# A change to a kernel

A Trainium2 kernel in raw Bass for eight cores. Each change is traced through the code before it is run; then its result is given, and at the end why.

## The inputs

From the reference program:

~~~python
kernel_name = 'mk_macaron_d1_jaxref_1024_a3c2a1'
def setup_inputs(seed: int = 0):
    np.random.seed(seed)
    _w = jnp.asarray
    def _L0_attn_setup():
        import jax, jax.numpy as jnp
        import numpy as np
        import math
        N_HEADS, D_HEAD, D_MODEL = (16, 64, 1024)
        B, S = (4, 2048)
        NEG_MASK = -100000.0
        key = jax.random.key(seed)
        ks = jax.random.split(key, 9)
        bound = math.sqrt(6.0 / (D_MODEL + D_HEAD))
        def w(k):
            return jax.random.uniform(k, (N_HEADS, D_MODEL, D_HEAD), jnp.float32, -bound, bound)
        return {'x': jax.random.normal(ks[0], (B, S, D_MODEL), jnp.float32), 'Q_w': w(ks[1]), 'Q_b': jnp.zeros((N_HEADS, D_HEAD), jnp.float32), 'K_w': w(ks[2]), 'K_b': jnp.zeros((N_HEADS, D_HEAD), jnp.float32), 'V_w': w(ks[3]), 'V_b': jnp.zeros((N_HEADS, D_HEAD), jnp.float32), 'O_w': jax.random.uniform(ks[4], (N_HEADS, D_HEAD, D_MODEL), jnp.float32, -bound, bound), 'O_b': jnp.zeros((D_MODEL,), jnp.float32)}
    _L0_attn_in = _L0_attn_setup()
    def _L0_ffn_setup():
        import jax, jax.numpy as jnp
        import numpy as np
        D_MODEL, D_FF, RANK = (1024, 4096, 256)
        B, S = (4, 4096)
        key = jax.random.key(seed)
        ks = jax.random.split(key, 7)
        return {'x': jax.random.normal(ks[0], (B, S, D_MODEL), dtype=jnp.float32), 'U1': jax.random.normal(ks[1], (D_MODEL, RANK), dtype=jnp.float32) * 0.02, 'V1': jax.random.normal(ks[2], (RANK, D_FF), dtype=jnp.float32) * 0.02, 'b1': jnp.zeros((D_FF,), dtype=jnp.float32), 'U2': jax.random.normal(ks[3], (D_FF, RANK), dtype=jnp.float32) * 0.02, 'V2': jax.random.normal(ks[4], (RANK, D_MODEL), dtype=jnp.float32) * 0.02, 'b2': jnp.zeros((D_MODEL,), dtype=jnp.float32)}
    _L0_ffn_in = _L0_ffn_setup()
    _d = {
        "L0_attn_x": _L0_attn_in["x"],
        "L0_attn_Q_w": _L0_attn_in["Q_w"],
        "L0_attn_Q_b": _L0_attn_in["Q_b"],
        "L0_attn_K_w": _L0_attn_in["K_w"],
        "L0_attn_K_b": _L0_attn_in["K_b"],
        "L0_attn_V_w": _L0_attn_in["V_w"],
        "L0_attn_V_b": _L0_attn_in["V_b"],
        "L0_attn_O_w": _L0_attn_in["O_w"],
        "L0_attn_O_b": _L0_attn_in["O_b"],
        "L0_ffn_U1": _L0_ffn_in["U1"],
        "L0_ffn_V1": _L0_ffn_in["V1"],
        "L0_ffn_b1": _L0_ffn_in["b1"],
        "L0_ffn_U2": _L0_ffn_in["U2"],
        "L0_ffn_V2": _L0_ffn_in["V2"],
        "L0_ffn_b2": _L0_ffn_in["b2"],
    }
    _x0 = _d["L0_attn_x"]
    _d["L0_attn_x"] = jax.random.normal(jax.random.fold_in(jax.random.key(seed), 1), (8, 2048, 1024), dtype=_x0.dtype)
    del _x0
    return _d
~~~

## The kernel

This version passes the check below. Parts that the changes do not touch are left out, as marked.

~~~python
import collections
import itertools
import numpy as np
import ml_dtypes
import concourse.bass as bass
import concourse.mybir as mybir
from concourse.bass_utils import run_bass_kernel_spmd
F32 = mybir.dt.float32
BF16 = mybir.dt.bfloat16
AF = mybir.ActivationFunctionType
OP = mybir.AluOpType
AX = mybir.AxisListType
S = 2048
D = 1024
NM = D // 128
NP = 8
RK = 256
DF = 4096
NF = DF // 128
TC = 512
NCH = S // TC
EPS = 1e-5
KB = 1024
C_B1, C_B2, C_QB, C_KB, C_OB, NCOL = 0, 32, 40, 48, 56, 64
class Queue:
    def __init__(self, nc, name):
        self.sem = nc.alloc_semaphore("q_" + name)
        self.name = name
        self.n = 0
        self.items = []
        self.passed = {}
    def need(self, *tokens):
        for t in tokens:
            if t is None:
                continue
            if isinstance(t, list):
                self.need(*t)
                continue
            sem, val = t
            if self.passed.get(id(sem), 0) >= val:
                continue
            self.passed[id(sem)] = val
            self.items.append(lambda e, sem=sem, val=val: e.wait_ge(sem, val))
    def do(self, fn):
        self.n += 1
        self.items.append(lambda e, fn=fn: fn(e).then_inc(self.sem, 1))
        return (self.sem, self.n)
    def run(self, fn):
        self.items.append(fn)
    def drained(self):
        return (self.sem, self.n)
    def play(self, e):
        for f in self.items:
            f(e)
class Landing:
    def __init__(self, nc, name):
        self.sem = nc.alloc_semaphore("d_" + name)
        self.n = 0
    def load(self, q, out, src):
        self.n += 16
        q.items.append(lambda e, out=out, src=src: e.dma_start(out, src).then_inc(self.sem, 16))
        return (self.sem, self.n)
def build_nc(debug=()):
    nc = bass.Bass("TRN2", target_bir_lowering=False, dynamic_dma_scratch_size=2048)
    def dram(name, shape, dt=F32, kind="ExternalInput"):
        return nc.dram_tensor(name, shape, dt, kind=kind).ap()
# ... lines 67 to 76 left out
    d_vb = dram("vb", [1, D])
    d_cb = dram("cbf", [128, 4, 128], BF16)
    d_cf = dram("cf", [128, 2, 128])
    d_of = dram("of", [128, 128])
# ... lines 81 to 87 left out
    PE, ACT, DVE, POOL, SP = (Queue(nc, n) for n in ("pe", "act", "dve", "pool", "sp"))
    pos = [2176]
    def region(size):
        o = pos[0]
        pos[0] += size
        assert pos[0] <= 229344, pos[0]
        return o
    def at(name, shape, dt, off):
        return nc.alloc_sbuf_tensor_at(name, [128] + shape, dt, offset=off)
    R_X, R_YB, R_AT = region(64 * KB), region(32 * KB), region(32 * KB)
    R_V, R_QK, R_PT, R_W = region(24 * KB), region(24 * KB), region(8 * KB), region(16 * KB)
    R_SQ, R_RS, R_VAR = region(8 * KB), region(4 * KB), region(4 * KB)
    R_C = region(5 * KB)
    x = at("x", [NCH, NM, TC], F32, R_X)
    yb = at("yb", [NCH, NM, TC], BF16, R_YB)
    attn = at("attn", [NCH, NP, TC], BF16, R_AT)
    sq = at("sq", [NM, TC], BF16, R_SQ)
    rstd = at("rstd", [2, TC], F32, R_RS)
    var = at("var", [2, TC], F32, R_VAR)
    cbf = at("cb", [4, 128], BF16, R_C)
    sel = at("cfs", [2, 128], F32, R_C + KB)
    cols = at("cols", [NCOL], F32, R_C + 2 * KB)
    small = at("small", [40], F32, R_C + 2 * KB + 256)
    onef = at("onef", [128], F32, R_C + 2 * KB + 448)
    small2 = at("small2", [16], F32, R_C + 2 * KB + 960)
    vbr = at("vbr", [512], F32, R_C + 3 * KB)
    ones = cbf[:, 0, :]
    blk2 = cbf[:, 1, :]
    mask = cbf[:, 2:4, :]
    epsc = small[:, 0:1]
    b2h = small[:, 1:9]
    nmax = small[:, 9:17]
    ucol = small[:, 17:21]
    nbias = small[:, 21:25]
    b2c = small[:, 26:34]
    mb2 = small[:, 34:35]
    rmc = small[:, 35:37]
    nb0 = small2[:, 0:8]
    uc0 = small2[:, 8:12]
    km0 = small2[:, 12:16]
    ps = nc.alloc_psum_tensor("ps", [128, 8, 512], F32)
    bank_free = {b: None for b in range(8)}
    ld_cb, ld_cf, ld_of, ld_cols, ld_vb = (Landing(nc, n) for n in ("cb", "cf", "of", "cols", "vb"))
    t_cb = ld_cb.load(SP, cbf[:, :, :], d_cb)
    ld_x = [[Landing(nc, f"x{c}{i}") for i in range(4)] for c in range(NCH)]
    t_x = [[None] * 4 for _ in range(NCH)]
    def load_x(c, i):
        t_x[c][i] = ld_x[c][i].load(SP, x[:, c, 2 * i:2 * i + 2, :], d_x[c, :, 2 * i:2 * i + 2, :])
    t_eps = POOL.do(lambda e: e.memset(epsc, EPS))
    def ln_cast(c, i, xb, x_ready, free=None, q=DVE):
        q.need(x_ready, free)
        return q.do(lambda e: e.tensor_copy(xb[:, 2 * i:2 * i + 2, :], x[:, c, 2 * i:2 * i + 2, :]))
    def ln_square(q, i, src, ready, free, buf):
        o, a = buf[:, 2 * i:2 * i + 2, :], src[:, 2 * i:2 * i + 2, :]
        q.need(ready, free)
        if q is ACT:
            return q.do(lambda e: e.activation(o, a, AF.Square))
        return q.do(lambda e: e.tensor_tensor(o, a, a, OP.mult))
    def ln_sum(b, tiles, ready):
        PE.need(bank_free[b])
        t = None
        for m in range(NM):
            PE.need(ready[m // 2])
            f = lambda e, m=m: e.matmul(ps[:, b, :], ones, tiles[:, m, :], start=(m == 0), stop=(m == NM - 1))
            if m < NM - 1:
                PE.run(f)
            else:
                t = PE.do(f)
        return t
    def ln_var(slot, b1, t1, b2, t2, free):
        return ln_var2(slot, b2, t2, ln_var1(slot, b1, t1, free))
    def ln_var1(slot, b1, t1, free):
        ACT.need(t1, free)
        bank_free[b1] = ACT.do(lambda e: e.activation(rstd[:, slot, :], ps[:, b1, :], AF.Square))
        return bank_free[b1]
    def ln_var2(slot, b2, t2, t_sq):
        DVE.need(t_sq, t2)
        bank_free[b2] = DVE.do(lambda e: e.tensor_tensor(var[:, slot, :], ps[:, b2, :], rstd[:, slot, :], OP.subtract))
        return bank_free[b2]
    def ln_rstd(lo, hi, ready):
        ACT.need(ready, t_eps)
        t = ACT.do(lambda e: e.activation(var[:, lo:hi, :], var[:, lo:hi, :], AF.Ln, bias=epsc))
        ACT.need(t)
        return ACT.do(lambda e: e.activation(rstd[:, lo:hi, :], var[:, lo:hi, :], AF.Exp, scale=-0.5))
    def u1_half(F, c, m, b, xb, ready):
        PE.need(bank_free[b], ready, F["t_u1"])
        t = None
        for k in range(NM):
            f = lambda e, k=k: e.matmul(ps[:, b, :], F["u1"][:, k, 128 * m:128 * (m + 1)], xb[:, k, :],
                                        start=(k == 0), stop=(k == NM - 1))
            if k < NM - 1:
                PE.run(f)
            else:
                t = PE.do(f)
        return t
    def u1_evict_half(F, c, m, b, tok, t_rstd):
        DVE.need(tok, t_rstd, F["pb_free"][c % 2])
        t = DVE.do(lambda e: e.tensor_tensor(F["pb"][:, c % 2, m, :], ps[:, b, :], rstd[:, 0, :], OP.mult))
        bank_free[b] = t
        F["t_pb"].setdefault(c, []).append(t)
        F["rstd0_free"] = t
    def u1_chunk(F, c, banks, xb, ready):
        return [u1_half(F, c, m, banks[m], xb, ready) for m in range(2)]
    def u1_evict(F, c, banks, toks, t_rstd):
        for m in range(2):
            u1_evict_half(F, c, m, banks[m], toks[m], t_rstd)
    def ffn_v1(F, g):
        c, fc = divmod(g, NF)
        b = g % 3
        PE.need(F["t_pb"][c], F["t_v1"][fc // 4], F["t_gelu"].get(g - 3), bank_free[b])
        bank_free[b] = None
        PE.run(lambda e: e.matmul(ps[:, b, :], F["v1"][:, fc // 4, 0, 128 * (fc % 4):128 * (fc % 4 + 1)],
                                  F["pb"][:, c % 2, 0, :], start=True, stop=False))
        t = PE.do(lambda e: e.matmul(ps[:, b, :], F["v1"][:, fc // 4, 1, 128 * (fc % 4):128 * (fc % 4 + 1)],
                                     F["pb"][:, c % 2, 1, :], start=False, stop=True))
        if fc == NF - 1:
            F["pb_free"][c % 2] = t
        ACT.need(t, F["t_u2"].get(g - 4), t_cols)
        F["t_gelu"][g] = ACT.do(lambda e: e.activation(
            F["hb"][:, g % 4, :], ps[:, b, :], AF.Gelu_apprx_tanh, bias=cols[:, C_B1 + fc:C_B1 + fc + 1]))
    def ffn_u2(F, g):
        c, fc = divmod(g, NF)
        PE.need(F["t_gelu"][g], F["t_u2w"][fc // 4])
        t = None
        for m in range(2):
            if fc == 0:
                PE.need(bank_free[3 + m])
            f = lambda e, m=m: e.matmul(ps[:, 3 + m, :], F["u2"][:, fc, 128 * m:128 * (m + 1)],
                                        F["hb"][:, g % 4, :], start=(fc == 0), stop=(fc == NF - 1))
            if m == 0:
                PE.run(f)
            else:
                t = PE.do(f)
        F["t_u2"][g] = t
        if fc == NF - 1:
            DVE.need(t, F["qm_free"][c % 2])
            t0 = DVE.do(lambda e: e.tensor_scalar(F["qm"][:, c % 2, 0, :], ps[:, 3, :], 0.5, None, OP.mult))
            ACT.need(t, F["qm_free"][c % 2])
            t1 = ACT.do(lambda e: e.activation(F["qm"][:, c % 2, 1, :], ps[:, 4, :], AF.Copy, scale=0.5))
            bank_free[3], bank_free[4] = t0, t1
            F["t_qm"][c] = [t0, t1]
    def ffn_v2(F, c, m, b):
        PE.need(F["t_qm"][c], F["t_v2"], bank_free[b])
        PE.run(lambda e: e.matmul(ps[:, b, :], F["v2"][:, 0, 128 * m:128 * (m + 1)], F["qm"][:, c % 2, 0, :],
                                  start=True, stop=False))
        t = PE.do(lambda e: e.matmul(ps[:, b, :], F["v2"][:, 1, 128 * m:128 * (m + 1)], F["qm"][:, c % 2, 1, :],
                                     start=False, stop=True))
        if m == NM - 1:
            F["qm_free"][c % 2] = t
        DVE.need(t, F["t_b2"], F["t_xin"][c, m])
        t = DVE.do(lambda e: e.scalar_tensor_tensor(
            x[:, c, m, :], ps[:, b, :], F["b2"][:, m:m + 1], x[:, c, m, :], OP.add, OP.add))
        bank_free[b] = t
        return t
    def new_ffn(**kw):
        F = dict(t_pb={}, t_gelu={}, t_u2={}, t_qm={}, pb_free=[None, None], qm_free=[None, None],
                 rstd0_free=None, t_xin={})
        F.update(kw)
        return F
    u1b = at("u1b", [NM, RK], BF16, R_PT)
    v2b = at("v2b", [2, D], BF16, R_V + 16 * KB)
    v1b = at("v1b", [8, 2, 512], BF16, R_AT)
    u2b = at("u2b", [NF, RK], BF16, R_AT + 16 * KB)
    NST = 6
    stg = at("stg", [NST, 1024], F32, R_V)
    hb = at("hb", [4, TC], BF16, R_QK)
    pb = at("pb", [2, 2, TC], BF16, R_QK + 4 * KB)
    qm = at("qm", [2, 2, TC], BF16, R_QK + 8 * KB)
    mu01 = at("mu01", [2, TC], F32, R_QK + 20 * KB)
    mu23 = at("mu23", [2, TC], F32, R_V + 20 * KB)
    mu = [mu01[:, 0, :], mu01[:, 1, :], mu23[:, 0, :], mu23[:, 1, :]]
    v2r = at("v2r", [2, D], BF16, R_W)
    rmb = at("rmb", [2, 128], BF16, R_V + 15 * KB)
    ld_st = [Landing(nc, f"st{i}") for i in range(NST)]
    st_free = [None] * NST
    st_n = [0]
    def stage(src):
        i = st_n[0] % NST
        st_n[0] += 1
        SP.need(st_free[i])
        return i, ld_st[i].load(SP, stg[:, i, :], src)
    u1_st = [stage(d_u1[i].rearrange("p c r -> p (c r)")) for i in range(2)]
    for i in range(4):
        load_x(0, i)
    t_cols = ld_cols.load(SP, cols[:, :], d_cols)
    t_of = ld_of.load(SP, onef[:, :], d_of)
    F1 = new_ffn(b2=b2c, u1=u1b, v1=v1b, u2=u2b, v2=v2b, hb=hb, pb=pb, qm=qm, t_v1=[None] * 8, t_u2w=[None] * 8)
    w_in = {}
    def load_v1u2(j):
        w_in["v1", j] = stage(d_v1[j].rearrange("p a f -> p (a f)"))
        w_in["u2", j] = stage(d_u2[j].rearrange("p c r -> p (c r)"))
    def cast_v1u2(j):
        i, t = w_in["v1", j]
        DVE.need(t)
        st_free[i] = F1["t_v1"][j] = DVE.do(lambda e, i=i: e.tensor_copy(
            v1b[:, j].rearrange("p a f -> p (a f)"), stg[:, i, :]))
        i, t = w_in["u2", j]
        POOL.need(t)
        st_free[i] = F1["t_u2w"][j] = POOL.do(lambda e, i=i: e.tensor_copy(
            u2b[:, 4 * j:4 * j + 4, :].rearrange("p c r -> p (c r)"), stg[:, i, :]))
    def load_v2():
        for r in range(2):
            w_in["v2", r] = stage(d_v2[r])
    def center_v2():
        F1["t_v2"], F1["t_v2r"] = [], []
        for r in range(2):
            i, t_ld = w_in["v2", r]
            POOL.need(t_ld)
            F1["t_v2r"].append(POOL.do(lambda e, i=i, r=r: e.tensor_copy(v2r[:, r, :], stg[:, i, :])))
            DVE.need(t_ld)
            t = DVE.do(lambda e, i=i, r=r: e.tensor_reduce(rmc[:, r:r + 1], stg[:, i, :], AX.X, OP.add))
            DVE.need(t)
            t = DVE.do(lambda e, r=r: e.tensor_scalar(rmc[:, r:r + 1], rmc[:, r:r + 1], 1.0 / D, None, OP.mult))
            DVE.need(t, st_free[3], st_free[4])
            t = DVE.do(lambda e, i=i, r=r: e.tensor_scalar(
                v2b[:, r, :], stg[:, i, :], rmc[:, r:r + 1], None, OP.subtract))
            F1["t_v2"].append(t)
            st_free[i] = [t, F1["t_v2r"][r]]
            t = DVE.do(lambda e, r=r: e.tensor_copy(rmb[:, r, :], rmc[:, r:r + 1].broadcast_to([128, 128])))
            F1["t_v2"].append(t)
    def center_b2():
        DVE.need(t_b2h)
        t = DVE.do(lambda e: e.tensor_reduce(small[:, 37:38], b2h, AX.X, OP.add))
        PE.need(t, t_of, bank_free[6])
        t = PE.do(lambda e: e.matmul(ps[:, 6, 0:1], onef[:, :], small[:, 37:38], start=True, stop=True))
        DVE.need(t)
        t = DVE.do(lambda e: e.tensor_copy(mb2, ps[:, 6, 0:1]))
        bank_free[6] = t
        DVE.need(t)
        F1["t_b2"] = DVE.do(lambda e: e.tensor_scalar(b2c, b2h, mb2, None, OP.subtract))
    u1_cast = []
    for i in range(2):
        DVE.need(u1_st[i][1])
        u1_cast.append(DVE.do(lambda e, i=i: e.tensor_copy(
            u1b[:, 4 * i:4 * i + 4, :].rearrange("p c r -> p (c r)"), stg[:, u1_st[i][0], :])))
    PE.need(t_cb)
    for k in range(NM):
        PE.need(u1_cast[k // 4])
        f = lambda e, k=k: e.matmul(ps[:, 0, 0:RK], ones, u1b[:, k, :], start=(k == 0), stop=(k == NM - 1))
        if k < NM - 1:
            PE.run(f)
        else:
            t_cs = PE.do(f)
    ACT.need(t_eps)
    ACT.do(lambda e: e.activation(small[:, 25:26], epsc, AF.Ln))
    xb0 = yb[:, 0]
    cast0 = [ln_cast(0, 0, xb0, t_x[0][0])]
    DVE.need(t_cs)
    F1["t_u1"] = []
    for i in range(2):
        t = DVE.do(lambda e, i=i: e.tensor_tensor(
            u1b[:, 4 * i:4 * i + 4, :], stg[:, u1_st[i][0], :].rearrange("p (c r) -> p c r", c=4),
            ps[:, 0:1, 0:RK].broadcast_to([128, 4, RK]), OP.subtract))
        F1["t_u1"].append(t)
        st_free[u1_st[i][0]] = t
    bank_free[0] = t
    cast0 += [ln_cast(0, i, xb0, t_x[0][i]) for i in range(1, 4)]
    sq0 = [ln_square(ACT, i, xb0, cast0[i], None, sq) for i in range(4)]
    def pair_mm(b, lhs, tiles, i, ready):
        PE.need(ready)
        t = None
        for k in (2 * i, 2 * i + 1):
            f = lambda e, k=k: e.matmul(ps[:, b, :], lhs(k), tiles[:, k, :], start=(k == 0), stop=(k == NM - 1))
            if k < NM - 1:
                PE.run(f)
            else:
                t = PE.do(f)
        return t
    tk = [None, None]
    for i in range(4):
        t1 = pair_mm(5, lambda k: ones, xb0, i, cast0[i])
        if i == 3:
            t2 = pair_mm(6, lambda k: ones, sq, i, sq0[i])
        for m in range(2):
            tk[m] = pair_mm((7, 3)[m], lambda k, m=m: u1b[:, k, 128 * m:128 * (m + 1)], xb0, i, F1["t_u1"])
        if i < 3:
            pair_mm(6, lambda k: ones, sq, i, sq0[i])
    sq_free = t2
    t_r = ln_rstd(0, 1, ln_var(0, 5, t1, 6, t2, None))
    t_mu = {}
    ld_mu = [Landing(nc, f"mu{i}") for i in range(NCH)]
    def keep_mean(c, b, tok):
        DVE.need(tok, st_free[5] if c >= 2 else None)
        t_mu[c] = DVE.do(lambda e: e.tensor_copy(mu[c], ps[:, b, :]))
        bank_free[b] = [bank_free[b], t_mu[c]]
    L = {"sqf": sq_free, ("c", 0): cast0}
    keep_mean(0, 5, t1)
    ACT.do(lambda e: e.activation(small[:, 25:26], epsc, AF.Gelu_apprx_tanh))
    for j in range(3):
        load_v1u2(j)
    cast_v1u2(0)
    u1_evict(F1, 0, (7, 3), tk, t_r)
    load_v1u2(3)
    for i in range(2):
        load_x(1, i)
    DVE.need(t_cols)
    t_b2h = DVE.do(lambda e: e.tensor_scalar(b2h, cols[:, C_B2:C_B2 + 8], 0.5, None, OP.mult))
    t_yb = [None] * NCH
    sq1 = at("sq1", [NM, TC], BF16, R_W + 8 * KB)
    def ln1_prep(c, i):
        t = ln_cast(c, i, yb[:, c], t_x[c][i])
        L.setdefault(("c", c), []).append(t)
        L.setdefault(("s", c), []).append(ln_square(DVE, i, yb[:, c], t, L.get("sq1f"), sq1))
    def ln1_stat(c, b1, b2):
        a = ln_sum(b1, yb[:, c], L["c", c])
        b = ln_sum(b2, sq1, L["s", c])
        L["sq1f"] = b
        L["v", c] = ln_var(0, b1, a, b2, b, F1["rstd0_free"])
        keep_mean(c, b1, a)
    def x_center(c, m):
        DVE.need(t_mu[c], L["c", c][m // 2])
        F1["t_xin"][c, m] = DVE.do(lambda e: e.tensor_tensor(
            x[:, c, m, :], x[:, c, m, :], mu[c], OP.subtract))
    def mean_out(c, b):
        PE.need(F1["t_qm"][c], F1["t_v2"], bank_free[b])
        PE.run(lambda e: e.matmul(ps[:, b, :], rmb[:, 0, :], qm[:, c % 2, 0, :], start=True, stop=False))
        t = PE.do(lambda e: e.matmul(ps[:, b, :], rmb[:, 1, :], qm[:, c % 2, 1, :], start=False, stop=True))
        F1["qm_free"][c % 2] = t
        DVE.need(t, F1["t_b2"], [F1["t_xin"][c, m] for m in range(NM)])
        t = DVE.do(lambda e: e.scalar_tensor_tensor(
            mu[c][0:1], ps[0:1, b, :], mb2[0:1, :], mu[c][0:1], OP.add, OP.add))
        bank_free[b] = t
        SP.need(t)
        L["mud", c] = ld_mu[c].load(SP, s_mu[c:c + 1, :], mu[c][0:1])
    def ln2_tile(c, m, b):
        t = ffn_v2(F1, c, m, b)
        if m % 2:
            def square():
                L.setdefault(("s2", c), []).append(ln_square(ACT, m // 2, x[:, c], t, L["sqf"], sq))
            if c == NCH - 1:
                soon(1500, square)
            else:
                square()
    def ln2_stat(c, b):
        L["sqf"] = t = ln_sum(b, sq, L["s2", c])
        DVE.need(t, L.get("rstd1_free"))
        bank_free[b] = L["v2", c] = DVE.do(lambda e: e.tensor_copy(var[:, 1, :], ps[:, b, :]))
    def ln2_scale(c, m, q=DVE, slot=1):
        q.need(L["r2", c], L["u1", c])
        t = q.do(lambda e: e.tensor_tensor(yb[:, c, m, :], x[:, c, m, :], rstd[:, slot, :], OP.mult))
        L.setdefault(("y", c), []).append(t)
        if m == NM - 1:
            t_yb[c] = L["y", c]
            if slot == 1:
                L["rstd1_free"] = L["y", c]
    def f1_break(c, banks):
        lo = 0 if c + 1 < NCH else 1
        hi = 2 if c >= 1 else 1
        t = ln_rstd(lo, hi, [L.get(("v", c + 1)), L.get(("v2", c - 1))])
        if c >= 1:
            L["r2", c - 1] = t
        if c + 1 < NCH:
            tk = u1_chunk(F1, c + 1, banks, yb[:, c + 1], None)
            L["u1", c + 1] = tk
            u1_evict(F1, c + 1, banks, tk, t)
    L["u1", 0] = tk
    extra = {}
    def put(c, s, fn, *args):
        extra.setdefault(NF * c + s, []).append(lambda: fn(*args))
    for j in range(1, 8):
        put(0, 4 * j - 3, cast_v1u2, j)
    put(0, 1, load_v1u2, 4)
    put(0, 1, load_x, 1, 2)
    put(0, 5, load_v1u2, 5)
    put(0, 5, load_x, 1, 3)
    put(0, 9, load_v1u2, 6)
    put(0, 13, load_v1u2, 7)
    put(0, 17, load_v2)
    for i in range(4):
        put(0, 18 + i, load_x, 2, i)
        put(1, 5 + i, load_x, 3, i)
    for i, s in enumerate((18, 20, 23, 26)):
        put(0, s, ln1_prep, 1, i)
    put(0, 28, ln1_stat, 1, 5, 6)
    put(0, 29, f1_break, 0, (7, 5))
    put(0, 3, center_b2)
    put(0, 31, center_v2)
    for m in range(NM):
        put(0, 4 + 3 * m, x_center, 0, m)
        for c in range(1, NCH):
            put(c, (0, 1, 2, 5, 8, 11, 20, 21)[m] if c > 1 else (4, 7, 10, 13, 16, 19, 20, 21)[m], x_center, c, m)
    for c in range(1, NCH):
        for m in range(8):
            put(c, (3 if c > 1 else 5) + (3 * m) // 2, ln2_tile, c - 1, m, (7, 5, 6)[m % 3])
        put(c, 15 if c > 1 else 17, mean_out, c - 1, 6)
        put(c, 17 if c > 1 else 18, ln2_stat, c - 1, 7)
        if c + 1 < NCH:
            for i in range(4):
                put(c, 14 + i, ln1_prep, c + 1, i)
            put(c, 20, ln1_stat, c + 1, 6, 7)
        put(c, 23, f1_break, c, (5, 6))
        for m in range(8):
            put(c, 26 + (3 * m) // 4, ln2_scale, c - 1, m)
    def stream(F, chunks, head=()):
        n = chunks * NF
        for g in range(n + 2):
            if g < n:
                ffn_v1(F, g)
            for fn in extra.pop(g, []):
                fn()
            if g >= 2:
                u = g - 2
                if u % NF == 1:
                    ffn_u2(F, u - 1)
                if u % NF:
                    ffn_u2(F, u)
        assert not extra, extra.keys()
    ld_sc = [Landing(nc, f"sc{i}") for i in range(4)]
    t_sc = []
    def keep_weights():
        SP.need(F1["t_v1"], F1["t_u2w"], F1["t_u1"], F1["t_v2r"])
        t_sc.extend([ld_sc[0].load(SP, s_v1, v1b[:, :, :, :]), ld_sc[1].load(SP, s_u2, u2b[:, :, :]),
                     ld_sc[2].load(SP, s_u1, u1b[:, :, :]), ld_sc[3].load(SP, s_v2, v2r[:, :, :])])
    put(1, 9, keep_weights)
    V = [at(f"V{i}", [16, 2, 192], BF16, R_V + 12 * KB * i) for i in range(2)]
    QZ = [at(f"QZ{i}", [2, S], BF16, R_QK + 12 * KB * i) for i in range(2)]
    KM = [at(f"KM{i}", [S], BF16, R_QK + 12 * KB * i + 8 * KB) for i in range(2)]
    pt = at("pt", [4, 2, TC], BF16, R_PT)
    wqk = at("wqk", [2, NM, 128], BF16, R_W)
    wvb = at("wvb", [NM, 256], BF16, R_W + 4 * KB)
    wst = at("wst", [2, NM, 128], F32, R_W + 8 * KB)
    nsq_a = at("nsq_a", [8, TC], BF16, R_SQ)
    nsq_b = at("nsq_b", [3, TC], BF16, R_V + 12 * KB)
    LR = [at("LR0", [TC], F32, R_RS + 2 * KB), at("LR1", [TC], F32, R_VAR + 2 * KB)]
    ld_w = [Landing(nc, f"w{i}") for i in range(2)]
    w_stage_free = [None, None]
    t_w = {}
    wq_free = [None, None]
    wv_free = [None]
    vslot_free = [None, None]
    t_V = {}
    t_QK = {}
    qk_free = [None, None]
    t_nb = {}
    nsq_free = [t_sc] * 8
    nsqb_free = [None] * 3
    nsqb_n = [0]
    ab_n = [0]
    now = [0.0]
    agenda = []
    def soon(ns, fn):
        agenda.append((now[0] + ns, fn))
    def run_due(upto=None):
        t = now[0] if upto is None else upto
        for a in [a for a in agenda if a[0] <= t]:
            agenda.remove(a)
            a[1]()
    def main_bank():
        ab_n[0] += 1
        return 6 + ab_n[0] % 2
    def side_bank():
        return 6 + (ab_n[0] + 1) % 2
    def w_load(i, src, free=None):
        SP.need(w_stage_free[i], free)
        return ld_w[i].load(SP, wst[:, i], src)
    def w_cast(i, t_ld, dst, free):
        POOL.need(t_ld, free)
        w_stage_free[i] = POOL.do(lambda e: e.tensor_copy(dst, wst[:, i]))
        return w_stage_free[i]
    def qk_proj(p, which, ch, q=DVE, b=None):
        s = (p + 1) % 2
        b = main_bank() if b is None else b
        PE.need(t_w["qk"[which], p], t_yb[ch], bank_free[b])
        t = None
        for k in range(NM):
            f = lambda e, k=k: e.matmul(ps[:, b, :], wqk[:, which, k, :], yb[:, ch, k, :],
                                        start=(k == 0), stop=(k == NM - 1))
            if k < NM - 1:
                PE.run(f)
                yield 1
            else:
                t = PE.do(f)
        if ch == NCH - 1:
            wq_free[which] = t
        if p == 0:
            n = nsqb_n[0] % 3
            nsqb_n[0] += 1
        else:
            n = 4 * which + ch
        nsq, nfree = (nsq_b, nsqb_free) if p == 0 else (nsq_a, nsq_free)
        csl = slice(TC * ch, TC * (ch + 1))
        q.need(t, qk_free[s], t_cols)
        if p == 0 and which == 1:
            q.need(L["mud", 0 if ch < 2 else 1])
        toks = []
        if which == 0:
            for h in range(2):
                r = slice(64 * h, 64 * h + 64)
                toks.append(DVE.do(lambda e, r=r, h=h: e.tensor_scalar(
                    QZ[s][r, h, csl], ps[r, b, :], cols[r, C_QB + p:C_QB + p + 1], None, OP.add)))
        elif q is ACT:
            toks.append(ACT.do(lambda e: e.activation(
                KM[s][:, csl], ps[:, b, :], AF.Identity, bias=cols[:, C_KB + p:C_KB + p + 1])))
        else:
            toks.append(DVE.do(lambda e: e.tensor_scalar(
                KM[s][:, csl], ps[:, b, :], cols[:, C_KB + p:C_KB + p + 1], None, OP.add)))
        bank_free[b] = toks[-1]
        t_QK.setdefault(p, []).extend(toks)
        t_QK[p, which, ch] = toks
        def squares():
            DVE.need(toks, nfree[n] if p or nfree[n] else st_free[3])
            if which == 0:
                for h in range(2):
                    r = slice(64 * h, 64 * h + 64)
                    tn = DVE.do(lambda e, r=r, h=h: e.tensor_tensor(
                        nsq[r, n, :], QZ[s][r, h, csl], QZ[s][r, h, csl], OP.mult))
            else:
                tn = DVE.do(lambda e: e.tensor_tensor(nsq[:, n, :], KM[s][:, csl], KM[s][:, csl], OP.mult))
            L["n", p, which, ch] = (n, tn)
        if p == 0:
            squares()
        else:
            soon(1300, squares)
        yield 1
    def norm(p, which, ch, b=None):
        n, tn = L["n", p, which, ch]
        nsq, nfree = (nsq_b, nsqb_free) if p == 0 else (nsq_a, nsq_free)
        b = side_bank() if b is None else b
        PE.need(tn, bank_free[b])
        t = PE.do(lambda e: e.matmul(ps[:, b, :], blk2, nsq[:, n, :], start=True, stop=True))
        nfree[n] = t
        DVE.need(t)
        j = 4 * which + ch
        t = DVE.do(lambda e: e.tensor_reduce(nmax[:, j:j + 1], ps[:, b, :], AX.X, OP.max))
        bank_free[b] = t
        L["m", p] = t
        yield 1
    def bound(p):
        DVE.need(L["m", p])
        t = DVE.do(lambda e: e.tensor_reduce(ucol[:, 0:2], nmax.rearrange("p (a b) -> p a b", a=2), AX.X, OP.max))
        DVE.need(t)
        t = DVE.do(lambda e: e.scalar_tensor_tensor(ucol[:, 2:3], ucol[:, 0:1], 1e-12, ucol[:, 1:2],
                                                    OP.max, OP.mult))
        DVE.need(t)
        t = DVE.do(lambda e: e.tensor_scalar(ucol[:, 2:3], ucol[:, 2:3], 1e-30, None, OP.max))
        L["b", p] = t
    def bound_root(p):
        ACT.need(L["b", p])
        t = ACT.do(lambda e: e.activation(ucol[:, 3:4], ucol[:, 2:3], AF.Ln))
        ACT.need(t)
        L["u", p] = ACT.do(lambda e: e.activation(ucol[:, 3:4], ucol[:, 3:4], AF.Exp, scale=0.5))
    def bound_out(p):
        b = side_bank()
        PE.need(L["u", p], bank_free[b], t_cf)
        for h in range(2):
            f = lambda e, h=h: e.matmul(ps[:, b, h:h + 1], sel[:, h, :], ucol[:, 3:4], start=True, stop=True)
            if h == 0:
                PE.run(f)
            else:
                t = PE.do(f)
        DVE.need(t, L.get(("qkend", p - 2)))
        t = DVE.do(lambda e: e.tensor_copy(nbias[:, 2 * (p % 2):2 * (p % 2) + 2], ps[:, b, 0:2]))
        bank_free[b] = t
        t_nb[p] = t
        yield 1
    def bound0(cs):
        for c in cs:
            kc = km0[:, c:c + 1]
            DVE.need(L["m", 0])
            if c == 0:
                t = DVE.do(lambda e, kc=kc: e.tensor_copy(kc, nmax[:, 4:5]))
            else:
# ... lines 650 to 656 left out
    def bound0_root(cs):
        v = uc0[:, cs[0]:cs[-1] + 1]
        ACT.need(L["b0", cs[0]])
        t = ACT.do(lambda e: e.activation(v, v, AF.Ln))
        ACT.need(t)
        L["u0", cs[0]] = ACT.do(lambda e: e.activation(v, v, AF.Exp, scale=0.5))
    def bound0_out(cs):
# ... lines 664 to 666 left out
        for h in range(2):
            f = lambda e, h=h: e.matmul(ps[:, b, n * h:n * h + n], sel[:, h, :], v, start=True, stop=True)
            if h == 0:
                PE.run(f)
            else:
                t = PE.do(f)
# ... lines 673 to 676 left out
        bank_free[b] = t
# ... lines 678 to 681 left out
    def v_proj(gr, kt0, b=None):
        b = main_bank() if b is None else b
        PE.need(t_w["v", gr], t_yb[kt0 // 4], bank_free[b])
        for kt in (kt0, kt0 + 1):
            o = 256 * (kt - kt0)
            for k in range(NM):
# ... lines 688 to 690 left out
                if k < NM - 1:
                    PE.run(f)
                    if k % 2:
                        yield 1
# ... lines 695 to 704 left out
        bank_free[b] = td
# ... lines 706 to 708 left out
    def norm_mid(p, main, which):
        u = 0
        for _ in main:
            yield 1
            u += 1
            if u == 4:
                for w, ch in which:
                    yield from norm(p, w, ch)
    def go(gen):
        for _ in gen:
            pass
    def wqk_load(p, which):
        L["wl", p, which] = w_load(which, (d_wq if which == 0 else d_wk)[p])
    def wqk_cast(p, which):
        t_w["qk"[which], p] = w_cast(which, L["wl", p, which], wqk[:, which], wq_free[which])
    def wv_load(gr, j):
        L["vl", gr, j] = w_load(j, d_wv[2 * gr + j])
    def wv_cast(gr, j):
        t_w.setdefault(("v", gr), []).append(
            w_cast(j, L["vl", gr, j], wvb[:, :, 128 * j:128 * (j + 1)], wv_free[0]))
    t_vb = [None]
    def vb_load(gr):
        SP.need(L.get(("vbuse", gr - 1)))
        ld_vb.load(SP, vbr[:, 0:256], d_vb[0:1, 256 * gr:256 * (gr + 1)].partition_broadcast(128))
        t_vb[0] = ld_vb.load(SP, vbr[:, 256:512], d_vb[0:1, 256 * gr:256 * (gr + 1)].partition_broadcast(128))
    t_one, t_z = [], []
    def v_ones(i, k=None):
        POOL.need(st_free, L.get(("v1f", i)))
        v = V[i] if k is None else V[i][:, 4 * k:4 * k + 4]
        t_one.append(POOL.do(lambda e: e.memset(v[:, :, :, 64:128], 1.0)))
    def q_zeros(i):
        for h in range(2):
            r = slice(64 - 64 * h, 128 - 64 * h)
            POOL.need(POOL.drained())
            t_z.append(POOL.do(lambda e, h=h, r=r: e.memset(QZ[i][r, h, :], 0.0)))
        POOL.need(POOL.drained())
    first = [(d_wq, 0, wqk[:, 0]), (d_wk, 0, wqk[:, 1]), (d_wv, 0, wvb[:, :, 0:128]), (d_wv, 1, wvb[:, :, 128:256])]
    t_first = {}
    def first_load(n):
        i = n % 3
        SP.need(st_free[i])
        t_first[n] = ld_st[i].load(SP, stg[:, i, :], first[n][0][first[n][1]].rearrange("p a f -> p (a f)"))
    def first_cast(n):
        i = n % 3
        POOL.need(t_first[n], t_sc)
        dst = first[n][2]
        st_free[i] = POOL.do(lambda e: e.tensor_copy(dst, stg[:, i, :].rearrange("p (a f) -> p a f", a=NM)))
        if n < 2:
            t_w["qk"[n], 0] = st_free[i]
        else:
            t_w.setdefault(("v", 0), []).append(st_free[i])
    def first_stage():
        w_stage_free[0] = w_stage_free[1] = L["sq1f"]
        for w in range(2):
            wqk_load(1, w)
# ... lines 764 to 788 left out
    vslot_free = [t_one, t_one]
    stream(F1, NCH)
    POOL.need(F1["t_u2"][127], F1["t_gelu"][127])
    q_zeros(0)
    for b in range(3):
        bank_free[b] = [F1["t_gelu"][g] for g in range(125, 128) if g % 3 == b]
    def bridge():
        yield from v_proj(0, 6)
# ... lines 797 to 802 left out
        mean_out(3, main_bank())
        L["v1f", 1] = [F1["qm_free"][1], L["mud", 2], L["mud", 3]]
        qk_free[0] = [t_z[2:], F1["qm_free"][1]]
        yield 1
        yield 1
# ... lines 808 to 810 left out
        b = main_bank()
        L["sqf"] = t = ln_sum(b, sq, L["s2", 3])
        def root():
            ACT.need(t, t_eps, F1["rstd0_free"])
            bank_free[b] = tl = ACT.do(lambda e: e.activation(var[:, 0, :], ps[:, b, :], AF.Ln, bias=epsc))
            ACT.need(tl)
            L["r2", 3] = ACT.do(lambda e: e.activation(rstd[:, 0, :], var[:, 0, :], AF.Exp, scale=-0.5))
            for m in range(NM):
                soon(1500 + 700 * m, lambda m=m: ln2_scale(3, m, DVE, 0))
# ... lines 820 to 844 left out
    ORDER = [(0, 0), (1, 0), (0, 1), (1, 1), (2, 0), (2, 1), (3, 0), (3, 1)]
    ORDER7 = [(0, 0), (0, 1), (1, 0), (1, 1), (2, 0), (2, 1), (3, 0), (3, 1)]
    steps = []
    for p in range(NP):
        for it, (c, h) in enumerate(ORDER7 if p == NP - 1 else ORDER):
            n = 2 * c + 2
            for r in range(n):
# ... lines 852 to 856 left out
    LAG = 3
    def tile_cols(c, kt):
        return max(0, 128 * (kt - 4 * c))
    def qk_step(i):
# ... lines 861 to 870 left out
        for j in range(2):
            kt = 2 * r + j
            f = lambda e, j=j, kt=kt: e.matmul(
                ps[:, 2 * sl + j, lo:TC], KM[s][:, 128 * kt:128 * (kt + 1)],
                QZ[s][:, h, TC * c + lo:TC * (c + 1)], start=True, stop=True)
            if j == 0:
                PE.run(f)
            else:
                t = PE.do(f)
# ... lines 880 to 897 left out
    def av_step(i):
# ... lines 899 to 905 left out
        for j in range(2):
            kt = 2 * r + j
            lo = tile_cols(c, kt)
            f = lambda e, kt=kt, lo=lo, j=j: e.matmul(
                ps[:, b, lo:TC], V[gr % 2][:, kt, pr, 64 * h:64 * h + 128], pt[:, i % 4, j, lo:TC],
                start=(kt == 0), stop=(kt == 4 * c + 3), skip_group_check=True)
            if j == 0:
                PE.run(f)
            else:
                t = PE.do(f)
# ... lines 916 to 924 left out
        def invert():
            ACT.need(t_ln)
            tn.append(ACT.do(lambda e: e.activation(LR[q][vr, :], LR[q][vr, :], AF.Exp, scale=-1.0)))
        def multiply():
            DVE.need(tn, t_sc)
            td = DVE.do(lambda e: e.tensor_tensor(attn[vr, c, p, :], ps[vr, b, :], LR[q][vr, :], OP.mult))
            bank_free[b] = td
            LR_free[q] = td
            t_at[p, c, h] = td
# ... lines 934 to 942 left out
    def bound0_last():
        if ("u0", 3) not in L:
            run_due(1e12)
        yield from bound0_out((3,))
    def window(p):
# ... lines 948 to 955 left out
        after = {}
        if new:
            def new_v():
                vb_load(gr)
                for j in range(2):
                    wv_load(gr, j)
# ... lines 962 to 973 left out
        def one_norm(n):
            nonlocal root_at, bank_at
            if ("n", p + 1, n // 4, n % 4) not in L:
                run_due(1e12)
            yield from norm(p + 1, n // 4, n % 4)
            bank_at = now[0] + 1300
            if n == 7:
                bound(p + 1)
                root_at = now[0] + 2700
        def small(n, u):
            nonlocal root_at
            if pend and now[0] >= max(bank_at, square_at.get(pend[0], 1e12)) and (u <= 5 or n >= 9):
                yield from one_norm(pend.pop(0))
            elif root_at is not None and ("u", p + 1) not in L and now[0] >= root_at:
                bound_root(p + 1)
                root_at += 1700
            elif root_at is not None and ("u", p + 1) in L and now[0] >= max(root_at, bank_at) and u <= 5:
                root_at = None
                yield from bound_out(p + 1)
        for n, mk in enumerate(mains):
            u = 0
            for _ in mk():
# ... lines 996 to 1029 left out
    WO = (2, 3, 4, 5, 6, 7, 0, 1)
    def wo_load(n):
        SP.need(wos_free[n % 3], vslot_free[0])
        L["wo", n] = ld_wo[n % 3].load(SP, wos[:, n % 3], d_wo[WO[n]])
    def wo_cast(n):
        m = WO[n]
        DVE.need(L["wo", n], wv_free[0], w_stage_free, wq_free[m] if m < 2 else None)
        wos_free[n % 3] = t_wo[m] = DVE.do(lambda e: e.tensor_copy(wo[:, m], wos[:, n % 3]))
        if n + 3 < NM:
            wo_load(n + 3)
    def o_most(c, m):
# ... lines 1041 to 1043 left out
        for k in range(NP - 1):
            PE.need([t_at[k, c, h] for h in range(2)])
            f = lambda e, k=k: e.matmul(ps[:, b, :], wo[:, m, k, :], attn[:, c, k, :], start=(k == 0), stop=(k == NP - 2))
            if k < NP - 2:
                PE.run(f)
                yield 1
            else:
                t = PE.do(f)
        DVE.need(t, t_cols)
        bank_free[b] = DVE.do(lambda e: e.scalar_tensor_tensor(
            x[:, c, m, :], ps[:, b, :], cols[:, C_OB + m:C_OB + m + 1], x[:, c, m, :], OP.add, OP.add))
        yield 1
    def o_last(c, m, b=None):
        b = main_bank() if b is None else b
        PE.need(t_wo[m], bank_free[b], [t_at[NP - 1, c, h] for h in range(2)])
        t = PE.do(lambda e: e.matmul(ps[:, b, :], wo[:, m, NP - 1, :], attn[:, c, NP - 1, :], start=True, stop=True))
        DVE.need(t)
        t = DVE.do(lambda e: e.tensor_tensor(x[:, c, m, :], ps[:, b, :], x[:, c, m, :], OP.add))
        bank_free[b] = t
        t_x2[c][m] = t
        yield 1
    def ln3_cast(c, i):
        if ("c3", c) not in L:
            L["c3", c], L["s3", c] = [None] * 4, [None] * 4
        t = ln_cast(c, i, xb3[c % 2], t_x2[c][2 * i:2 * i + 2], L.get(("xb3f", c % 2)))
        L["c3", c][i] = t
        L["s3", c][i] = ln_square(POOL, i, xb3[c % 2], t, [nsq_free, L.get("sq3f")], sq)
    ln3_prep = ln3_cast
    def ffn2_weights():
        SP.need(L["ybend"], t_sc)
        F2["t_v1"] = [ld_sc[0].load(SP, v1c[:, :, :, :], s_v1)] * 8
        F2["t_u2w"] = [ld_sc[1].load(SP, u2c[:, :, :], s_u2)] * 8
        SP.need(L["qk6"])
        F2["t_u1"] = ld_sc[2].load(SP, u1c[:, :, :], s_u1)
    o_left = collections.deque((c, m) for c in range(NCH) for m in WO)
    O_GATE = (9, 17, 29)
    def window7():
        last = collections.deque((c, n) for c in range(NCH - 1) for n in range(NM))
        stage, since, k1 = 0, 0, {}
        while o_left or last or stage < 6:
            moved = False
            if last and rounds[0] >= O_GATE[last[0][0]] and (last[0][0] == 0 or stage >= 3):
# ... lines 1086 to 1090 left out
                if (c, n) == (0, NM - 1):
                    stage, since = 1, 0
                moved = True
            if stage == 1 and since >= 3:
                b1 = main_bank()
                k1["t1"] = ln_sum(b1, xb3[0], L["c3", 0])
                for m in range(NM):
                    yield 1
                k1["t1"] = ln_var1(0, b1, k1["t1"], None)
                stage, since, moved = 2, 0, True
            elif stage == 2 and since >= 2:
                b2 = main_bank()
                t2 = ln_sum(b2, sq, L["s3", 0])
                L["sq3f"] = t2
                for m in range(NM):
                    yield 1
                k1["v"] = ln_var2(0, b2, t2, k1["t1"])
                stage, since, moved = 3, 0, True
            elif stage == 3 and since >= 1:
                L["r3", 0] = ln_rstd(0, 1, k1["v"])
                F2["pb_free"][0] = wos_free
                L["xb3f", 0] = []
                stage, since = 4, 0
            elif stage in (4, 5) and since >= 2:
# ... lines 1115 to 1119 left out
                L["xb3f", 0].append(t)
                stage, since, moved = stage + 1, 1, True
            if o_left and (len(o_left) > 2 or rounds[0] >= 40):
                yield from o_most(*o_left.popleft())
                since += 1
                moved = True
            if not moved:
                if rounds[0] >= 40:
# ... lines 1128 to 1130 left out
    hooks = {(6, 4): lambda: [wo_load(n) for n in range(3)]}
    for n, k in enumerate(((6, 11), (6, 14), (6, 18), (6, 22), (6, 26), (6, 30), (7, 0), (7, 2))):
        hooks[k] = lambda n=n: wo_cast(n)
    hooks[7, 14] = ffn2_weights
# ... lines 1135 to 1152 left out
        for _ in range(60):
# ... lines 1154 to 1158 left out
    def pull(upto):
        nonlocal acc
        while acc < upto:
            got = next(win, None)
            if not got:
                return
            acc += got
            now[0] += 216 * got
            run_due()
# ... lines 1168 to 1216 left out
    go(win)
    for n, b in enumerate((6, 7, 4, 3, 5)):
        go(o_last(3, WO[n], b))
    F2["t_v2"] = None
    SP.need(t_av[len(steps) - 1], t_at[7, 3, 1])
    F2["t_v2"] = ld_sc[3].load(SP, v2c[:, :, :], s_v2)
    F2["qm_free"] = [[t_av[len(steps) - 1]], [t_av[len(steps) - 1]]]
    for g in range(-4, 0):
# ... lines 1225 to 1230 left out
    def mean_load(c):
        SP.need(L["mud", c], t_av[len(steps) - 1], [F2["t_xin"][c - 2, m] for m in range(NM)] if c >= 2 else None)
        t_mu2[c] = ld_mu2[c % 2].load(SP, mu2[:, c % 2, :], s_mu[c:c + 1, :].partition_broadcast(128))
    def mean_in(c, m):
        DVE.need(t_mu2[c], L["c3", c][m // 2], t_x2[c][m])
        F2["t_xin"][c, m] = DVE.do(lambda e: e.tensor_tensor(
            x[:, c, m, :], x[:, c, m, :], mu2[:, c % 2, :], OP.add))
    def out_tile(c, m, b):
        t = ffn_v2(F2, c, m, b)
        SP.need(t)
        ld_out.load(SP, d_out[c, :, m, :], x[:, c, m, :])
    def f2_stat(c, b1, b2):
        a = ln_sum(b1, xb3[c % 2], L["c3", c])
        b = ln_sum(b2, sq, L["s3", c])
        L["sq3f"] = b
        L["v3", c] = ln_var(0, b1, a, b2, b, F2["rstd0_free"])
    def f2_break(c):
        t = ln_rstd(0, 1, L["v3", c + 1])
        tk = u1_chunk(F2, c + 1, (6, 7), xb3[(c + 1) % 2], None)
        L["xb3f", (c + 1) % 2] = tk
        u1_evict(F2, c + 1, (6, 7), tk, t)
    extra = {}
    for n, b in ((5, 5), (6, 6), (7, 7)):
# ... lines 1254 to 1278 left out
def host_inputs(inputs):
    f = lambda n: np.asarray(inputs["L0_" + n])
    x = f("attn_x")
    def proj(w):
        w = w.transpose(1, 0, 2).reshape(NM, 128, NP, 128)
        return np.ascontiguousarray(w.transpose(2, 1, 0, 3))
    cols = np.zeros((128, NCOL), np.float32)
    for off, v in ((C_B1, f("ffn_b1")), (C_B2, f("ffn_b2")), (C_QB, f("attn_Q_b")), (C_KB, f("attn_K_b")),
                   (C_OB, f("attn_O_b"))):
        v = v.reshape(-1, 128).T
        cols[:, off:off + v.shape[1]] = v
    cbf = np.zeros((128, 4, 128), np.float32)
    cbf[:, 0] = 1.0 / D
    cbf[0:64, 1, 0:64] = 1.0
    cbf[64:128, 1, 64:128] = 1.0
    cbf[:, 2] = cbf[:, 3] = np.triu(np.ones((128, 128), np.float32))
    cf = np.zeros((128, 2, 128), np.float32)
    cf[0, 0, :] = -0.125
    cf[64, 1, :] = -0.125
    c = np.ascontiguousarray
    common = dict(
# ... lines 1300 to 1305 left out
        cols=cols, vb=c(f("attn_V_b").reshape(1, D)),
        cbf=cbf.astype(ml_dtypes.bfloat16), cf=cf, of=np.full((128, 128), 1.0 / D, np.float32))
    return [dict(common, x=c(x[b].reshape(NCH, TC, NM, 128).transpose(0, 3, 2, 1))) for b in range(8)]
def kernel(**inputs):
    in_maps = host_inputs(inputs)
    nc = build_nc()
    res = run_bass_kernel_spmd(nc, in_maps, core_ids=list(range(8)))
    out = np.empty((8, S, D), np.float32)
    for b in range(8):
        out[b] = res.results[b]["out"].transpose(0, 3, 2, 1).reshape(S, D)
    return out
~~~

## The check

Each version is built for the chip and then run in the instruction-level simulator with its race detector on. The run must end, and the outputs must be finite and agree with the reference within bounds. A version can fail by a data race, a semaphore race, a deadlock, NaN or inf, wrong values, a read of memory that it has not written, or a refusal by the build. The simulator fills memory that was never written with NaN and refuses most reads of bytes that still belong to an earlier tile. The race detector takes semaphore waits and drains, with what follows from them, as order. Queue order serves between TensorE's matmuls and transposes, except in the row-tile case below; on another engine it does not order a compute instruction's write after an earlier compute instruction's read, whatever the distance. It also counts as data races, when nothing orders them, two engines on one PSUM bank and 32-partition quadrant, reads included; two matmuls from different row tiles of one tiling mode into one bank and quadrant; and two Pool instructions in which different Q7 cores both read or both write the same 16 partitions, the cores being counted from each operand's start partition. A wait on an engine's compute instruction covers its earlier compute instructions. Most reads of SBUF or PSUM bytes last written under another tensor's name are refused, padding included.

## Change 1, to the kernel above

~~~diff
--- before.py
+++ after.py
@@ -288,9 +288,9 @@
     def load_v2():
         for r in range(2):
             w_in["v2", r] = stage(d_v2[r])
-    def center_v2():
-        F1["t_v2"], F1["t_v2r"] = [], []
-        for r in range(2):
+    F1["t_v2"], F1["t_v2r"] = [], []
+    def center_v2(*rs):
+        for r in rs:
             i, t_ld = w_in["v2", r]
             POOL.need(t_ld)
             F1["t_v2r"].append(POOL.do(lambda e, i=i, r=r: e.tensor_copy(v2r[:, r, :], stg[:, i, :])))
@@ -321,7 +321,13 @@
         u1_cast.append(DVE.do(lambda e, i=i: e.tensor_copy(
             u1b[:, 4 * i:4 * i + 4, :].rearrange("p c r -> p (c r)"), stg[:, u1_st[i][0], :])))
     PE.need(t_cb)
+    def warm(n):
+        for _ in range(n):
+            PE.run(lambda e: e.matmul(ps[:, 4, :], ones, cbf[:, :, :], start=True, stop=True))
+    warm(6)
     for k in range(NM):
+        if k == 4:
+            warm(3)
         PE.need(u1_cast[k // 4])
         f = lambda e, k=k: e.matmul(ps[:, 0, 0:RK], ones, u1b[:, k, :], start=(k == 0), stop=(k == NM - 1))
         if k < NM - 1:
@@ -332,17 +338,20 @@
     ACT.do(lambda e: e.activation(small[:, 25:26], epsc, AF.Ln))
     xb0 = yb[:, 0]
     cast0 = [ln_cast(0, 0, xb0, t_x[0][0])]
-    DVE.need(t_cs)
     F1["t_u1"] = []
-    for i in range(2):
-        t = DVE.do(lambda e, i=i: e.tensor_tensor(
+    def u1_center(i):
+        DVE.need(t_cs)
+        t = DVE.do(lambda e: e.tensor_tensor(
             u1b[:, 4 * i:4 * i + 4, :], stg[:, u1_st[i][0], :].rearrange("p (c r) -> p c r", c=4),
             ps[:, 0:1, 0:RK].broadcast_to([128, 4, RK]), OP.subtract))
         F1["t_u1"].append(t)
         st_free[u1_st[i][0]] = t
-    bank_free[0] = t
-    cast0 += [ln_cast(0, i, xb0, t_x[0][i]) for i in range(1, 4)]
-    sq0 = [ln_square(ACT, i, xb0, cast0[i], None, sq) for i in range(4)]
+        bank_free[0] = t
+    u1_center(0)
+    cast0 += [ln_cast(0, i, xb0, t_x[0][i]) for i in range(1, 3)]
+    u1_center(1)
+    cast0.append(ln_cast(0, 3, xb0, t_x[0][3]))
+    sq0 = [ln_square(ACT if i < 3 else DVE, i, xb0, cast0[i], None, sq) for i in range(4)]
     def pair_mm(b, lhs, tiles, i, ready):
         PE.need(ready)
         t = None
@@ -354,16 +363,29 @@
                 t = PE.do(f)
         return t
     tk = [None, None]
-    for i in range(4):
-        t1 = pair_mm(5, lambda k: ones, xb0, i, cast0[i])
-        if i == 3:
-            t2 = pair_mm(6, lambda k: ones, sq, i, sq0[i])
+    def first_mean(i):
+        return pair_mm(5, lambda k: ones, xb0, i, cast0[i])
+    def first_square(i):
+        return pair_mm(6, lambda k: ones, sq, i, sq0[i])
+    def first_p(i):
         for m in range(2):
-            tk[m] = pair_mm((7, 3)[m], lambda k, m=m: u1b[:, k, 128 * m:128 * (m + 1)], xb0, i, F1["t_u1"])
-        if i < 3:
-            pair_mm(6, lambda k: ones, sq, i, sq0[i])
+            tk[m] = pair_mm((7, 3)[m], lambda k, m=m: u1b[:, k, 128 * m:128 * (m + 1)], xb0, i, F1["t_u1"][i // 2])
+    warm(8)
+    first_mean(0)
+    warm(3)
+    first_square(0)
+    first_p(0)
+    first_mean(1)
+    first_p(1)
+    first_square(1)
+    first_mean(2)
+    t1 = first_mean(3)
+    first_p(2)
+    first_square(2)
+    t2 = first_square(3)
+    first_p(3)
+    warm(10)
     sq_free = t2
-    t_r = ln_rstd(0, 1, ln_var(0, 5, t1, 6, t2, None))
     t_mu = {}
     ld_mu = [Landing(nc, f"mu{i}") for i in range(NCH)]
     def keep_mean(c, b, tok):
@@ -372,14 +394,16 @@
         bank_free[b] = [bank_free[b], t_mu[c]]
     L = {"sqf": sq_free, ("c", 0): cast0}
     keep_mean(0, 5, t1)
+    t = ln_var1(0, 5, t1, None)
+    bank_free[5] = [t, t_mu[0]]
+    t_r = ln_rstd(0, 1, ln_var2(0, 6, t2, t))
     ACT.do(lambda e: e.activation(small[:, 25:26], epsc, AF.Gelu_apprx_tanh))
     for j in range(3):
         load_v1u2(j)
     cast_v1u2(0)
     u1_evict(F1, 0, (7, 3), tk, t_r)
     load_v1u2(3)
-    for i in range(2):
-        load_x(1, i)
+    load_x(1, 0)
     DVE.need(t_cols)
     t_b2h = DVE.do(lambda e: e.tensor_scalar(b2h, cols[:, C_B2:C_B2 + 8], 0.5, None, OP.mult))
     t_yb = [None] * NCH
@@ -447,21 +471,23 @@
     for j in range(1, 8):
         put(0, 4 * j - 3, cast_v1u2, j)
     put(0, 1, load_v1u2, 4)
-    put(0, 1, load_x, 1, 2)
+    put(0, 1, load_x, 1, 1)
     put(0, 5, load_v1u2, 5)
-    put(0, 5, load_x, 1, 3)
+    put(0, 5, load_x, 1, 2)
     put(0, 9, load_v1u2, 6)
+    put(0, 9, load_x, 1, 3)
     put(0, 13, load_v1u2, 7)
     put(0, 17, load_v2)
     for i in range(4):
         put(0, 18 + i, load_x, 2, i)
         put(1, 5 + i, load_x, 3, i)
-    for i, s in enumerate((18, 20, 23, 26)):
+    for i, s in enumerate((19, 21, 24, 26)):
         put(0, s, ln1_prep, 1, i)
     put(0, 28, ln1_stat, 1, 5, 6)
     put(0, 29, f1_break, 0, (7, 5))
     put(0, 3, center_b2)
-    put(0, 31, center_v2)
+    put(0, 31, center_v2, 0)
+    put(1, 2, center_v2, 1)
     for m in range(NM):
         put(0, 4 + 3 * m, x_center, 0, m)
         for c in range(1, NCH):
~~~

### Trace

1. The hunks in order.
 - `center_v2(*rs)`: the lists `F1["t_v2"]` and `F1["t_v2r"]` are now made once outside, and the loop runs over the given r. It touches v2r, v2b, rmb, rmc and staging slots.
 - `warm(n)`: n dummy matmuls into PSUM bank 4, six of them before and three within the column-sum loop on bank 0.
 - `u1_center(i)` is split out of the loop and interleaved with the x casts. `sq0[3]` moves from ACT to DVE.
 - The first statistics are reordered: bank 5 (mean), bank 6 (squares), banks 7 and 3 (U1 halves). `first_p` waits only on `F1["t_u1"][i // 2]`.
 - `ln_rstd(... ln_var ...)` is removed from before `keep_mean(0, 5, t1)`. After it come `ln_var1`, a new `bank_free[5]`, and `ln_var2`.
 - `load_x(1, i)`: later slots, one at a time.
 - `ln1_prep(1, i)` at 19, 21, 24, 26. `center_v2` at g=31 for r=0 and g=34 for r=1.

2. `center_v2`. Staging counts: U1 takes slots 0 and 1, the sixteen V1/U2 loads take numbers 2 to 17, and V2 takes numbers 18 and 19, which are slots 0 and 1. Does r=1 three steps later break a consumer? `ffn_v2` for chunk 0 first comes from `put(1, 5, ...)`, g=37, and reads `F1["t_v2"]` by then four entries long. `keep_weights` is at g=41 and reads both `t_v2r` tokens. `mean_out` is at g=49. The wait `DVE.need(t, st_free[3], st_free[4])` that protects rmb (15 KiB into R_V, slot 3) and v2b (16 KiB, slot 4) is kept in each trip. Whether a `first_load` falls between g=31 and g=34, when `st_free[1]` would be stale, depends on `put` calls in lines left out, so nothing is concluded there.

3. `warm`. The output `ps[:, 4, :]` is 512 fp32, one bank; the moving operand `cbf[:, :, :]` is 4 × 128 bf16 = 512 columns, all of it loaded by the DMA behind `PE.need(t_cb)`, which precedes `warm(6)`. Does anything else use bank 4? Its first real user is `ffn_u2` with `start=(fc == 0)`, also on PE, and the bank's readers come after that. Between TensorE writes of one row tile queue order serves. The three matmuls at k == 4 sit inside the open group of bank 0, but a `start=True` clears bits only in its own 2 KiB bank, as the Trainium skill's PSUM page says, so bank 0 keeps its bits.

4. `u1_center`. DVE numbers by hand: u1 casts 1 and 2, cast0[0] 3, center 0 is 4, casts 1 and 2 are 5 and 6, center 1 is 7, cast 3 is 8, `sq0[3]` 9. Center 0 overwrites `u1b[:, 0:4]`, which the column-sum matmuls read; `DVE.need(t_cs)` covers all eight of them, center 1 included, since the wait has already been passed on that queue. `bank_free[0]` ends with token 7, the later of the two. The closure takes `i` as an argument, so no late binding occurs.

5. Reordered matmuls. For i=0 and 1, `first_p` reads u1b blocks 0 to 3 and waits token 4; for i=2 and 3 it reads blocks 4 to 7 and waits token 7. Every `first_p(i)` follows `first_mean(i)`, whose wait covers `cast0[i]`. Each bank sees k=0 first and k=7 last: bank 5 in order 0,1,2,3; bank 6 likewise; banks 7 and 3 likewise. Can PE wait for a token behind itself? PE waits 3, ACT square 0, 4, 5, ACT square 1, 6, 8, ACT square 2, 9; DVE 4 needs only `t_cs`. No cycle.

6. `sq0[3]` on DVE. It waits cast token 8 and writes `sq[:, 6:8]`, an SBUF tile with two inputs starting at partition 0. The later ACT overwrite of sq waits `L["sqf"]`, which is `t2`, a matmul that waited token 9. Closed on that line.

7. Statistics of chunk 0 on bank 5. Before the change, `ln_var` came first: ACT squares bank 5, DVE's `ln_var2` does `DVE.need(t_sq, t2)`, and only then did `keep_mean` read bank 5 on DVE, so DVE's read stood behind ACT's. Now the sequence is
 `keep_mean(0, 5, t1)`: `DVE.need(tok, st_free[5] if c >= 2 else None)`, with tok = t1 and c = 0, then `tensor_copy(mu[c], ps[:, b, :])`, DVE token 10;
 `t = ln_var1(0, 5, t1, None)`: `ACT.need(t1, free)`, with free = None, then `activation(rstd[:, slot, :], ps[:, b1, :], AF.Square)`.
 Does any wait put one behind the other? ACT's waits so far are t_eps, cast tokens 3, 5, 6, 8 at most, and t1; none reaches DVE 10. DVE's waits so far are the loads, t_cs, its own tokens and t1; none reaches the ACT square of bank 5, whose token is first waited by `ln_var2`, after token 10. `keep_mean` does fold t_mu into `bank_free[5]`, yet `ln_var1` takes no wait from `bank_free`. The line `bank_free[5] = [t, t_mu[0]]` only guards later PE writers.

8. Correction to step 6's count of ACT waits in step 7: square 3 left ACT, so its highest cast token is 6. That leaves the order weaker still.

9. What the pair means. Two engines, ScalarE and VectorE, read the same bank over all four quadrants, released by the same token t1. The Trainium skill's PSUM page says a ScalarE read against a VectorE read on one bank and quadrant raises the collision error, reads included, and the check counts it as a race.

10. Remaining hunks. `load_x(1, 1)`, `(1, 2)`, `(1, 3)` are recorded at g=1, 5, 9, ahead of `ln1_prep` at g=19 to 26, so `t_x[1][i]` is set. `ln1_stat` at 28 follows all four preps and still calls `ln_var` before `keep_mean`, which keeps the old order there.

11. Weighing. The stale-slot question of step 2 rests on unseen lines. The bank 5 pair is unordered on every schedule and occurs at the very start of the kernel, with finite data and a buildable program. The forecast is a data race: a PSUM bank conflict between ACT's Square and DVE's copy of the mean.

Verdict before the run: it fails with a data race (chance of passing: 5 in 100).

### Result

The version failed with a data race.

~~~text
PsumBankConflict: PSUM bank conflict (core 0): DVE READ(ps) and the earlier Activation READ(ps) both use PSUM bank 5, partitions 0-31, and nothing orders them: the earlier instruction is Activation instruction #5 and engine DVE is only synchronized with Activation instructions through #3.
Prior Instruction I-5584 : ACT Activation out=[dt.float32@rstd_47_set:[[1024, 128], [1, 512]]] in=[dt.float32@ps_set+2560:[[4096, 128], [1, 512]], 0, 1, 0] func=ActivationFunctionType.Square  update:S[q_act]++1
Current Instruction I-7223 : DVE TensorCopy out=[dt.float32@mu01_64_set:[[1024, 128], [1, 512]]] in=[dt.float32@ps_set+2560:[[4096, 128], [1, 512]]]  update:S[q_dve]++1
~~~

## Trying a fix

Step 7 found it. Activation instruction #5 is the Square in `ln_var1(0, 5, t1, None)`; the DVE copy is `keep_mean(0, 5, t1)`, with DVE synchronized only through #3. Passing `t_mu[0]` as `free` supplies the missing order and keeps the copy first.

~~~diff
--- before.py
+++ after.py
@@ -395,5 +395,5 @@
     L = {"sqf": sq_free, ("c", 0): cast0}
     keep_mean(0, 5, t1)
-    t = ln_var1(0, 5, t1, None)
+    t = ln_var1(0, 5, t1, t_mu[0])
     bank_free[5] = [t, t_mu[0]]
     t_r = ln_rstd(0, 1, ln_var2(0, 6, t2, t))
~~~

`ACT.need(t1, free)` now waits for the DVE copy, so the two reads of bank 5 are ordered. The copy waits only on `t1`, whose matmuls need no later ACT result, so no cycle arises. `ln1_stat` already has the opposite but complete order. The remaining risk is step 2: a left-out `first_load` could meet staging slot 1 before `center_v2` runs for r=1. That is possible but looks unlikely. Chance of passing: 85 in 100.

The patched version passed the check.

The run confirms that `t_mu[0]` as `free` orders ACT's `Square` after DVE's copy, and the check found no second fault; the patched version was not run on a chip. The patch cures the fault and keeps every hunk. It gives up only the unordered start of two reads that may not overlap. The forecast's "looks unlikely" about `first_load` is a guess at left-out `put` calls.

## Why change 1 failed

Two engines on one PSUM bank and quadrant need an order between them, reads included; the check's text and the PSUM page give the rule. Before the change, `DVE.need(t_sq, t2)` in `ln_var2` stood ahead of the copy on DVE's queue and held it behind ACT's read.

A chip could be harmed too: the Trainium skill measures ScalarE read with VectorE read on one bank and quadrant as a collision, mostly with wrong data. Both reads start from one token, so overlap is likely; not run.

The trace in hindsight. The forecast was right. Steps 7 and 9 decided it.

Step 8 is false in "That leaves the order weaker still": ACT's direct cast waits do end at token 6, but `t1` already carries DVE token 8, because `first_mean(3)` waits for `cast0[3]`. The copy is token 10, so the finding stands.

Step 1's count of the warm matmuls is incomplete: `warm(8)`, `warm(3)` and `warm(10)` stand among the first statistics. They write only bank 4, so step 3's argument covers them.

Step 2's doubt about a stale slot between g=31 and g=34 rests on left-out `put` calls. The patched version keeps the split `center_v2`, and the check found no failure there; the unseen lines remain unread. The warm matmuls, the split centering and the moved square also remain in the patched version.

To carry over. When accesses by two engines to one PSUM bank and quadrant are reordered, reads included, check that one still waits for the other, directly or through other waits; a shared wait on the producing matmul and a later `bank_free` list do not order two reads.
